# A change to a kernel

A Trainium2 kernel in raw Bass. Each change is traced through the code before it is run; then its result is given, and at the end why.

## The inputs

The reference program's inputs, by name, type and shape:

~~~text
x: float32 [8, 512, 1024]
cond_2048: float32 [8, 1024]
L0_cond_Wq: float32 [16, 512, 32]
L0_cond_Wk: float32 [16, 512, 32]
L0_cond_Wv: float32 [16, 512, 32]
L0_cond_Wo: float32 [512, 512]
L1_cond_coupling: float32 [1024, 1024]
L1_cond_bias: float32 [1024]
~~~

## The kernel

This version passes the check below.

~~~python
import concourse.bass as bass
from concourse import mybir
from contextlib import ExitStack
import struct
F32 = mybir.dt.float32
F16 = mybir.dt.float16
I32 = mybir.dt.int32
ALU = mybir.AluOpType
ACT = mybir.ActivationFunctionType
AX = mybir.AxisListType
P = 128
B = 8
T = 512
N = 1024
NC = N // P
KT = T // P
DK = 32
VROW = 2 * DK
COLS = NC * B
BANK = 512
NBANK = 8
HALVES = N // BANK
TILES = BANK // P
MASKED = -1e30
DT, EPS, ALPHA, BETA, CLAMP = 0.01, 0.08, 0.7, 0.8, 20.0
SHIFT = ALPHA / BETA
STAGES = 4
STEPS = T
RISE = DT / 2 * EPS
STEP = [DT / 2, DT / 2, DT, DT / 6]
THIRD = 5592405 / 2 ** 24
G1 = [1 - BETA * RISE, 1.0, 0.0]
G2 = [1 - BETA * RISE * G1[0], -BETA * RISE * G1[1], 1.0]
G3 = [1 - 2 * BETA * RISE * G2[0], -2 * BETA * RISE * G2[1], -2 * BETA * RISE * G2[2]]
P_SUM = [(k == 0) + 2 * G1[k] + 2 * G2[k] + G3[k] for k in range(3)]
Q_SUM = [-DT * RISE * G2[0], 1 - DT * RISE * G2[1], 2 - DT * RISE * G2[2]]
def single(x):
    return struct.unpack("f", struct.pack("f", x))[0]
CURVE = single(-STEP[3] / 3)
OFFSET = single((STEP[3] + THIRD) / CURVE)
Q_STEP = [single(THIRD * Q_SUM[1]), single(Q_SUM[2] / Q_SUM[1])]
Q_KEPT = 1 - THIRD - Q_STEP[0] * Q_STEP[1] - (CURVE * OFFSET - STEP[3] - THIRD)
P_ALL = 1 + P_SUM[2]
CHUNKS = [(0, 3), (3, 8)]
NCH = len(CHUNKS)
ORDER = [(0, 0), (0, 1), (1, 0), (1, 1)]
PARTS = 2
FIRST, REST = range(PARTS)
SQ = 32
STRIPS = P // SQ
ROWS = PARTS * B
PE_STAGES = 2
UNROLLED = 2
TANH_SCALE = 4096.0
COUP_EXP = 14
DRIVE_LOADS = 8
MATRICES = 4
FILLED = MATRICES + 8
STORE_STEPS = 32
def build(nc, x, x_pt, cond, cond_p, wq, wk, wv, wo, coupling_t, bias_p, out_pt):
    ctx = ExitStack()
    with ctx:
        def sb(name, shape, dt=F32):
            return ctx.enter_context(nc.sbuf_tensor(name, shape, dt))
        def sem(name):
            return ctx.enter_context(nc.semaphore(name))
        drive = sb("drive", [P, T + 2, COLS])
        steps = drive[:, 1:1 + T, :]
        drive_cols = drive[:, :, :].rearrange("p t c -> p (t c)")
        coup = sb("coup", [P, NC, PARTS, STRIPS, NC, SQ], F16)
        tanh_parts = sb("tanh_parts", [P, 2, NC, ROWS], F16)
        turned_sums = sb("turned_sums", [P, NC, SQ])
        xb = sb("xb", [P, KT, N])
        w_qkv = sb("w_qkv", [P, KT, 3 * DK])
        q_aug = sb("q_aug", [P, N])
        k_aug = sb("k_aug", [P, N])
        head_t = sb("head_t", [P, BANK])
        wo_sum = sb("wo_sum", [P, T])
        mask_v = sb("mask_v", [P, N])
        mask_bc = mask_v[0:DK + 1, :]
        v_t = mask_v[VROW:VROW + DK, :]
        v_sb = sb("v_sb", [P, NC, DK])
        stack_sum = v_sb[:, 0:STRIPS, :]
        probs = sb("probs", [P, 2, N])
        probs_t = sb("probs_t", [P, NC, BANK])
        neg_max = sb("neg_max", [P, NC])
        row_sum = sb("row_sum", [P, NC])
        inv_sum = sb("inv_sum", [P, NC])
        row_scale = sb("row_scale", [P, NC])
        ident = sb("ident", [P, P])
        stack = sb("stack", [P, P // DK, DK])
        ones_row = sb("ones_row", [1, P])
        col_max = sb("col_max", [P, NC])
        all_max = sb("all_max", [P, 1])
        top = sb("top", [1, 1])
        power = sb("power", [P, 1])
        inv_power = sb("inv_power", [P, 1])
        coup_scale = sb("coup_scale", [P, 1])
        cond_sb = sb("cond_sb", [P, NC, B])
        bias_sb = sb("bias_sb", [P, NC])
        step_scale = sb("step_scale", [P, STAGES])
        states = iter(range(0, KT * N, COLS))
        def state():
            first = next(states)
            return xb[:, :, :].rearrange("p c n -> p (c n)")[:, first:first + COLS]
        q_st = [state() for s in range(STAGES)]
        q_raw = state()
        tanh_sb = state()
        square = state()
        square0 = state()
        cubic = state()
        base = state()
        z = state()
        z2 = state()
        z3 = state()
        z_first_part = state()
        forecast = state()
        drive_step = state()
        less_q = state()
        tanh_hat = state()
        p_st = state()
        p_raw = state()
        bias_b = state()
        drive_b = state()
        drive_p = state()
        g0 = state()
        y = state()
        y_less = state()
        q_share = state()
        rise = state()
        q_sum = [state() for k in range(3)]
        p_sum = [state() for k in range(4)]
        z_rest = state()
        ps = ctx.enter_context(nc.psum_tensor("ps", [P, NBANK, BANK], F32))
        score_ps = [ps[:, 0:2, :].rearrange("p a n -> p (a n)"), ps[:, 2:4, :].rearrange("p a n -> p (a n)")]
        turn_ps = [ps[:, 4, :], ps[:, 5, :]]
        head_ps = ps[:, 6, :]
        out_ps = [ps[:, 7, :], ps[:, 6, :]]
        qkv_ps = score_ps[0]
        small_ps = ps[:, 7, :]
        coup_loaded = [sem(f"coup_loaded{c}") for c in range(NC)]
        consts_loaded = sem("consts_loaded")
        wo_loaded = sem("wo_loaded")
        drive_loaded = sem("drive_loaded")
        x_loaded = sem("x_loaded")
        mask_loaded = sem("mask_loaded")
        stored = sem("stored")
        pool_ready = sem("pool_ready")
        stack_ready = sem("stack_ready")
        wo_summed = sem("wo_summed")
        wo_ready = sem("wo_ready")
        maxes_ready = sem("maxes_ready")
        max_turned = sem("max_turned")
        top_ready = sem("top_ready")
        max_spread = sem("max_spread")
        scale_ready = sem("scale_ready")
        coup_high = sem("coup_high")
        coup_low = sem("coup_low")
        setup = sem("setup")
        qkv_done = sem("qkv_done")
        q_ready = sem("q_ready")
        k_ready = sem("k_ready")
        v_copied = sem("v_copied")
        mask_row_ready = sem("mask_row_ready")
        v_turned = sem("v_turned")
        v_ready = sem("v_ready")
        scores_done = sem("scores_done")
        max_ready = sem("max_ready")
        probs_ready = sem("probs_ready")
        turned = [sem("turned0"), sem("turned1")]
        turned_copied = [sem("turned_copied0"), sem("turned_copied1")]
        head_done = sem("head_done")
        head_ready = sem("head_ready")
        inv_ready = sem("inv_ready")
        row_scale_ready = sem("row_scale_ready")
        out_done = sem("out_done")
        out_added = sem("out_added")
        product_done = [sem(f"product_done{j}") for j in range(NCH)]
        product_turned = [sem(f"product_turned{j}") for j in range(NCH)]
        q_next = [sem(f"q_next{j}") for j in range(NCH)]
        tanh_ready = [sem(f"tanh_ready{j}") for j in range(NCH)]
        first_ready = [sem(f"first_ready{j}") for j in range(NCH)]
        rest_ready = [sem(f"rest_ready{j}") for j in range(NCH)]
        start_ready = sem("start_ready")
        start_done = sem("start_done")
        start_turned = sem("start_turned")
        forecast_ready = sem("forecast_ready")
        hat_ready = sem("hat_ready")
        square_ready = sem("square_ready")
        cubic_ready = sem("cubic_ready")
        base_ready = sem("base_ready")
        z_ready = sem("z_ready")
        z_rest_ready = sem("z_rest_ready")
        p_ready = sem("p_ready")
        q_share_ready = sem("q_share_ready")
        clipped = sem("clipped")
        traced = sem("traced")
        drive_p_ready = sem("drive_p_ready")
        def cols(t, blocks):
            return t[:, B * blocks[0]:B * blocks[1]]
        def by_block(t, blocks):
            return cols(t, blocks).rearrange("p (c b) -> p c b", b=B)
        def product(stage, j):
            w = CHUNKS[j][1] - CHUNKS[j][0]
            return ps[:, NCH * (stage % 2) + j, 0:w * SQ]
        def turned_sum(j, part):
            return turned_sums[:, CHUNKS[j][0]:CHUNKS[j][1], B * part:B * (part + 1)]
        def first_sums():
            return turned_sums[:, :, B * FIRST:B * (FIRST + 1)]
        def all_blocks(t):
            return t.rearrange("p (c b) -> p c b", b=B)
        def tanh_part(parity, j, part):
            return tanh_parts[:, parity, CHUNKS[j][0]:CHUNKS[j][1], B * part:B * (part + 1)]
        def coup_stage(c):
            first = T - (NC - c) * N // COLS
            return steps[:, first:first + N // COLS, :].rearrange("p t c -> p (t c)")
        def coup_strip(c, g):
            return coup_stage(c).rearrange("p (c g i) -> p g c i", g=STRIPS, i=SQ)[:, g, :, :]
        def wait_if_any(engine, semaphore, count):
            if not (isinstance(count, int) and count == 0):
                engine.wait_ge(semaphore, count)
        block = ctx.enter_context(nc.Block())
        @block.sync
        def _(sp):
            for i, w in enumerate((wq, wk, wv)):
                sp.dma_start(w_qkv[:, :, DK * i:DK * (i + 1)],
                             w.rearrange("(c p) d -> p c d", p=P)).then_inc(consts_loaded, 16)
            sp.dma_start(cond_sb[:, :, :], cond_p).then_inc(consts_loaded, 16)
            sp.dma_start(bias_sb[:, :], bias_p).then_inc(consts_loaded, 16)
            def load(b):
                wait_if_any(sp, qkv_done, b)
                sp.dma_start(xb[:, :, :], x[bass.ds(b, 1), :, :].rearrange("o (c p) n -> p (o c) n", p=P))\
                  .then_inc(x_loaded, 16)
                wait_if_any(sp, k_ready, b)
                wait_if_any(sp, mask_row_ready, b)
                sp.dma_start(mask_bc[:, :], cond[bass.ds(b, 1), :].broadcast_to([DK + 1, N]))\
                  .then_inc(mask_loaded, 16)
            load(0)
            for c in range(NC):
                sp.dma_start(coup_stage(c), coupling_t[P * c:P * (c + 1), :]).then_inc(coup_loaded[c], 16)
            for i in range(DRIVE_LOADS):
                if i == DRIVE_LOADS - DRIVE_LOADS // 4:
                    sp.wait_ge(coup_high, NC)
                    sp.wait_ge(coup_low, NC)
                s = slice(i * T // DRIVE_LOADS, (i + 1) * T // DRIVE_LOADS)
                sp.dma_start(steps[:, s, :], x_pt[:, s, :]).then_inc(drive_loaded, 16)
            with sp.Fori(1, B) as b:
                load(b)
            with sp.Fori(0, T // STORE_STEPS) as i:
                sp.wait_ge(traced, i * STORE_STEPS + (1 + STORE_STEPS))
                sp.dma_start(out_pt[:, bass.ds(i * STORE_STEPS, STORE_STEPS), :],
                             steps[:, bass.ds(i * STORE_STEPS, STORE_STEPS), :]).then_inc(stored, 16)
            sp.wait_ge(stored, 16 * (T // STORE_STEPS))
        @block.gpsimd
        def _(pool):
            nc.gpsimd.memset(ident[:, :], 0.0).then_inc(pool_ready, 1)
            pool.wait_ge(pool_ready, 1)
            nc.gpsimd.memset(stack[:, :, :], 0.0).then_inc(pool_ready, 1)
            pool.wait_ge(pool_ready, 2)
            nc.gpsimd.affine_select(out=ident[:, :], in_=ident[:, :], compare_op=ALU.not_equal, fill=1.0,
                                    base=0, pattern=[[-1, P]], channel_multiplier=1).then_inc(pool_ready, 1)
            pool.wait_ge(pool_ready, 3)
            nc.gpsimd.affine_select(out=stack[:, :, :], in_=stack[:, :, :], compare_op=ALU.not_equal,
                                    fill=1.0, base=0, pattern=[[-DK, P // DK], [-1, DK]],
                                    channel_multiplier=1).then_inc(pool_ready, 1)
            fills = [(wo_sum[:, :], 0.0), (ones_row[:, :], 1.0), (head_t[:, :], 0.0),
                     (q_aug[:, :], 0.0), (k_aug[:, :], 0.0), (q_aug[DK:DK + 1, :], 1.0),
                     (drive[:, 0, :], 0.0), (drive[:, 1 + T, :], 0.0)]
            for i, (buffer, value) in enumerate(fills):
                pool.wait_ge(pool_ready, 4 + i)
                nc.gpsimd.memset(buffer, value).then_inc(pool_ready, 1)
        @block.scalar
        def _(act):
            act.dma_start(probs[:, :, :].rearrange("p a (c n) -> p (a c) n", n=T),
                          wo.rearrange("(c p) n -> p c n", p=P)).then_inc(wo_loaded, 16)
            def copy_turned(b, t):
                act.wait_ge(turned[1], b * NC + (t + 1))
                q0 = P * (t % TILES)
                if t % TILES == 0:
                    wait_if_any(act, head_done, b * HALVES + t // TILES)
                nc.scalar.activation(probs_t[:, 4:8, q0:q0 + P],
                                     turn_ps[1].rearrange("p (k q) -> p k q", q=P), ACT.Copy)\
                  .then_inc(turned_copied[1], 1)
            def copy_q_v(b):
                act.wait_ge(qkv_done, b + 1)
                nc.scalar.activation(q_aug[0:DK, :], qkv_ps[0:DK, :], ACT.Copy).then_inc(q_ready, 1)
                nc.scalar.activation(v_t[:, :], qkv_ps[2 * DK:3 * DK, :], ACT.Copy).then_inc(v_copied, 1)
            def copy_head(b, half):
                act.wait_ge(head_done, b * HALVES + (half + 1))
                wait_if_any(act, out_done, b * NC + TILES * half)
                nc.scalar.activation(head_t[:, :], head_ps, ACT.Copy).then_inc(head_ready, 1)
            def attend(b, more):
                for t in range(NC):
                    act.wait_ge(max_ready, b * NC + (t + 1))
                    if t < 2:
                        wait_if_any(act, turned[1], b * NC)
                    else:
                        act.wait_ge(turned[1], b * NC + (t - 1))
                    nc.scalar.activation(probs[:, t % 2, :], score_ps[t % 2], ACT.Exp,
                                         bias=neg_max[:, t:t + 1],
                                         accum_out=row_sum[:, t:t + 1]).then_inc(probs_ready, 1)
                    if t == TILES + 1:
                        copy_head(b, 0)
                    if t >= 1:
                        copy_turned(b, t - 1)
                if more:
                    copy_q_v(b + 1)
                copy_turned(b, NC - 1)
                copy_head(b, 1)
            act.wait_ge(pool_ready, FILLED)
            copy_q_v(0)
            act.wait_ge(scale_ready, 1)
            for c in range(NC):
                for g in range(STRIPS):
                    last = nc.scalar.activation(coup[:, c, 0, g, :, :], coup_strip(c, g), ACT.Copy,
                                                scale=coup_scale[:, 0:1])
                last.then_inc(coup_high, 1)
            attend(0, True)
            with act.Fori(1, B - 1) as b:
                attend(b, True)
            attend(B - 1, False)
            def tanh(q, j, count):
                act.wait_ge(q_next[j], count)
                nc.scalar.activation(cols(tanh_sb, CHUNKS[j]), cols(q, CHUNKS[j]), ACT.Tanh)\
                  .then_inc(tanh_ready[j], 1)
            def first_part_as_now(parity, j, count):
                act.wait_ge(tanh_ready[j], count)
                nc.scalar.activation(tanh_part(parity, j, FIRST), by_block(tanh_sb, CHUNKS[j]), ACT.Copy,
                                     scale=TANH_SCALE).then_inc(first_ready[j], 1)
            def first_part_from_forecast(parity, factor, forecasts, made):
                act.wait_ge(forecast_ready, forecasts)
                nc.scalar.activation(tanh_hat[:, :], forecast[:, :], ACT.Tanh, scale=factor)\
                  .then_inc(hat_ready, 1)
                act.wait_ge(hat_ready, forecasts)
                act.wait_ge(rest_ready[NCH - 1], made)
                for j in range(NCH):
                    nc.scalar.activation(tanh_part(parity, j, FIRST), by_block(tanh_hat, CHUNKS[j]), ACT.Copy,
                                         scale=TANH_SCALE).then_inc(first_ready[j], 1)
            for j in range(NCH):
                tanh(q_st[0], j, 1)
            for j in range(NCH):
                act.wait_ge(tanh_ready[j], 1)
                nc.scalar.activation(tanh_part(1, j, FIRST), by_block(tanh_sb, CHUNKS[j]), ACT.Copy,
                                     scale=TANH_SCALE).then_inc(start_ready, 1)
            for j in range(NCH):
                first_part_as_now(0, j, 1)
            nc.scalar.activation(square[:, :], q_st[0][:, :], ACT.Square).then_inc(square_ready, 1)
            with act.Fori(1, 1 + STAGES * STEPS, STAGES * UNROLLED) as now:
                for u in range(STAGES * UNROLLED):
                    s = u % STAGES
                    following = (s + 1) % STAGES
                    parity = following % 2
                    made = act.snap(now + 1)
                    q = q_st[following] if following else q_raw
                    for j in range(NCH):
                        tanh(q, j, made)
                        if following % 2 == 1:
                            first_part_as_now(parity, j, made)
                    if following == 0:
                        act.wait_ge(clipped, act.snap(now >> 2))
                    nc.scalar.activation(square[:, :], q_st[following][:, :], ACT.Square).then_inc(square_ready, 1)
                    if following % 2 == 1:
                        first_part_from_forecast(1 - parity, 2.0 if following == 1 else 1.5, act.snap(made >> 1), made)
                    if s == 0:
                        nc.scalar.activation(q_share[:, :], q_st[0][:, :], ACT.Copy, scale=Q_KEPT)\
                          .then_inc(q_share_ready, STAGES)
                    now = made
        @block.tensor
        def _(pe):
            pe.wait_ge(stack_ready, 1)
            pe.wait_ge(wo_loaded, 16)
            wo_rows = probs[:, :, :].rearrange("p a (c n) -> p (a c) n", n=T)
            for c in range(KT):
                last = nc.tensor.matmul(head_ps, stack_sum[:, :, :].rearrange("p g d -> p (g d)"), wo_rows[:, c, :],
                                        start=(c == 0), stop=(c == KT - 1))
            last.then_inc(wo_summed, 1)
            def scores(b, t):
                if t == 1:
                    wait_if_any(pe, probs_ready, b * NC)
                if t >= 2:
                    pe.wait_ge(probs_ready, b * NC + (t - 1))
                for h in range(HALVES):
                    last = nc.tensor.matmul(score_ps[t % 2][:, BANK * h:BANK * (h + 1)],
                                            q_aug[:, P * t:P * (t + 1)], k_aug[:, BANK * h:BANK * (h + 1)],
                                            start=True, stop=True)
                last.then_inc(scores_done, 1)
            def turn(b, t):
                pe.wait_ge(probs_ready, b * NC + (t + 1))
                for h in range(2):
                    if t == 0 and h == 0:
                        pe.wait_ge(v_ready, b + 1)
                    elif t == 0:
                        wait_if_any(pe, turned_copied[h], b * NC)
                    else:
                        pe.wait_ge(turned_copied[h], b * NC + t)
                    for k in range(4):
                        kb = 4 * h + k
                        last = nc.tensor.transpose(turn_ps[h][:, P * k:P * (k + 1)],
                                                   probs[:, t % 2, P * kb:P * (kb + 1)], ident[:, :])
                    last.then_inc(turned[h], 1)
            def head(b, half):
                for h in range(2):
                    pe.wait_ge(turned_copied[h], b * NC + TILES * (half + 1))
                if half == 0:
                    wait_if_any(pe, out_added, b * NC)
                else:
                    pe.wait_ge(out_added, b * NC + TILES)
                for k in range(NC):
                    g = k % STRIPS
                    last = nc.tensor.matmul(head_ps[DK * g:DK * (g + 1), :], v_sb[:, k, :], probs_t[:, k, :],
                                            start=(k < STRIPS), stop=(k >= NC - STRIPS),
                                            tile_position=(0, DK * g), skip_group_check=True)
                last.then_inc(head_done, 1)
            def output(b, t):
                pe.wait_ge(head_ready, b * HALVES + (t // TILES + 1))
                if t % TILES >= 2:
                    pe.wait_ge(out_added, b * NC + (t - 1))
                q0 = P * (t % TILES)
                nc.tensor.matmul(out_ps[t % 2], head_t[:, q0:q0 + P], wo_sum[:, :], start=True, stop=True)\
                  .then_inc(out_done, 1)
            def project(b):
                pe.wait_ge(x_loaded, b * 16 + 16)
                if not isinstance(b, int) or b > 0:
                    pe.wait_ge(probs_ready, b * NC - 1)
                for h in range(HALVES):
                    for c in range(KT):
                        last = nc.tensor.matmul(qkv_ps[0:3 * DK, BANK * h:BANK * (h + 1)], w_qkv[:, c, :],
                                                xb[:, c, BANK * h:BANK * (h + 1)],
                                                start=(c == 0), stop=(c == KT - 1))
                last.then_inc(qkv_done, 1)
            def attend(b, more):
                pe.wait_ge(v_copied, b + 1)
                wait_if_any(pe, turned_copied[0], b * NC)
                pe.wait_ge(q_ready, b + 1)
                pe.wait_ge(k_ready, b + 1)
                pe.wait_ge(mask_row_ready, b + 1)
                scores(b, 0)
                for c in range(NC):
                    last = nc.tensor.transpose(turn_ps[0][:, DK * c:DK * (c + 1)],
                                               v_t[:, P * c:P * (c + 1)],
                                               ident[VROW:VROW + DK, VROW:VROW + DK])
                last.then_inc(v_turned, 1)
                for t in range(1, NC):
                    scores(b, t)
                    if t == TILES + 1:
                        head(b, 0)
                    turn(b, t - 1)
                    if t > TILES + 1:
                        output(b, t - TILES - 2)
                if more:
                    project(b + 1)
                turn(b, NC - 1)
                for t in range(2, TILES):
                    output(b, t)
                head(b, 1)
                for t in range(TILES, NC):
                    output(b, t)
            pe.wait_ge(consts_loaded, 16 * 5)
            project(0)
            pe.wait_ge(maxes_ready, 2)
            pe.wait_ge(pool_ready, FILLED)
            nc.tensor.transpose(small_ps[0:1, 0:P], all_max[:, :], ident[:, :]).then_inc(max_turned, 1)
            pe.wait_ge(top_ready, 1)
            nc.tensor.matmul(small_ps[:, 0:1], ones_row[:, :], top[:, :], start=True, stop=True)\
              .then_inc(max_spread, 1)
            pe.wait_ge(wo_ready, 1)
            attend(0, True)
            with pe.Fori(1, B - 1) as b:
                attend(b, True)
            attend(B - 1, False)
            def products(s, kj, j, begins, ends):
                n0, n1 = CHUNKS[j]
                for k in range(*CHUNKS[kj]):
                    for part in range(PARTS):
                        for g in range(STRIPS):
                            last = nc.tensor.matmul(
                                product(s, j)[SQ * g:SQ * g + ROWS, :],
                                tanh_parts[:, s % 2, k, :],
                                coup[:, k, part, g, n0:n1, :].rearrange("p c i -> p (c i)"),
                                start=begins and k == CHUNKS[kj][0] and part == 0,
                                stop=ends and k == CHUNKS[kj][1] - 1 and part == PARTS - 1,
                                tile_position=(0, SQ * g), skip_group_check=True)
                return last
            pe.wait_ge(start_ready, NCH + 1)
            for kj, j in ORDER:
                last = products(1, kj, j, kj == 0, kj == NCH - 1)
            last.then_inc(start_done, 1)
            with pe.Fori(1, 1 + STAGES * STEPS, PE_STAGES) as now:
                for s in range(PE_STAGES):
                    seen = [False] * NCH
                    left = [NCH] * NCH
                    for place, (kj, j) in enumerate(ORDER):
                        if not seen[kj]:
                            pe.wait_ge(first_ready[kj], now)
                            pe.wait_ge(rest_ready[kj], now)
                            seen[kj] = True
                        left[j] -= 1
                        last = products(s, kj, j, left[j] == NCH - 1, left[j] == 0)
                        if left[j] == 0:
                            last.then_inc(product_done[j], 1)
                        if place == len(ORDER) // 2:
                            after = pe.snap(now + 1)
                    now = after
        @block.vector
        def _(dve):
            V = nc.vector
            def axpy(out, a, factor, c, op1=ALU.add):
                return V.scalar_tensor_tensor(out=out, in0=a, scalar=factor, in1=c, op0=ALU.mult, op1=op1)
            dve.wait_ge(pool_ready, MATRICES)
            for g in range(STRIPS):
                last = V.tensor_reduce(stack_sum[:, g, :], stack[:, :, :].rearrange("p i d -> p d i"), AX.X, ALU.add)
            last.then_inc(stack_ready, 1)
            dve.wait_ge(wo_summed, 1)
            dve.wait_ge(pool_ready, MATRICES + 1)
            V.tensor_copy(wo_sum[:, :], head_ps).then_inc(wo_ready, 1)
            def row_max(b, t):
                dve.wait_ge(scores_done, b * NC + (t + 1))
                V.tensor_reduce(neg_max[:, t:t + 1], score_ps[t % 2], AX.X, ALU.max, negate=True)\
                 .then_inc(max_ready, 1)
            def copy_turned_low(b, t):
                dve.wait_ge(turned[0], b * NC + (t + 1))
                q0 = P * (t % TILES)
                if t % TILES == 0:
                    wait_if_any(dve, head_done, b * HALVES + t // TILES)
                V.tensor_copy(probs_t[:, 0:4, q0:q0 + P], turn_ps[0].rearrange("p (k q) -> p k q", q=P))\
                 .then_inc(turned_copied[0], 1)
            def scale_rows(b, half):
                r = slice(TILES * half, TILES * (half + 1))
                dve.wait_ge(probs_ready, b * NC + TILES * (half + 1))
                V.reciprocal(inv_sum[:, r], row_sum[:, r]).then_inc(inv_ready, 1)
                dve.wait_ge(inv_ready, b * HALVES + (half + 1))
                V.tensor_tensor(row_scale[:, r].rearrange("p (c o) -> p c o", o=1),
                                inv_sum[:, r].rearrange("p (c o) -> p c o", o=1),
                                cond_sb[:, r, bass.ds(b, 1)], ALU.mult).then_inc(row_scale_ready, 1)
            def add_output(b, t):
                dve.wait_ge(out_done, b * NC + (t + 1))
                dve.wait_ge(row_scale_ready, b * HALVES + (t // TILES + 1))
                column = steps[:, :, bass.ds(b + B * t, 1)].rearrange("p t o -> p (t o)")
                axpy(column, out_ps[t % 2], row_scale[:, t:t + 1], column).then_inc(out_added, 1)
            dve.wait_ge(consts_loaded, 16 * 5)
            dve.wait_ge(pool_ready, FILLED)
            def scale_k(b):
                dve.wait_ge(qkv_done, b + 1)
                dve.wait_ge(mask_loaded, b * 16 + 16)
                axpy(k_aug[0:DK, :], qkv_ps[DK:2 * DK, :], DK ** -0.5, mask_bc[0:DK, :], ALU.mult)\
                    .then_inc(k_ready, 1)
                V.tensor_scalar(k_aug[DK:DK + 1, :], mask_bc[DK:DK + 1, :], -MASKED, MASKED, ALU.mult, ALU.add)\
                 .then_inc(mask_row_ready, 1)
            def attend(b, more):
                dve.wait_ge(v_turned, b + 1)
                V.tensor_copy(v_sb[:, :, :].rearrange("p c d -> p (c d)"), turn_ps[0][:, 0:NC * DK])\
                 .then_inc(v_ready, 1)
                for t in range(NC):
                    row_max(b, t)
                    if t >= 1:
                        copy_turned_low(b, t - 1)
                    if t == TILES + 1:
                        scale_rows(b, 0)
                    if t > TILES + 1:
                        if isinstance(b, int) and b == 0:
                            dve.wait_ge(drive_loaded, 16 * DRIVE_LOADS)
                        add_output(b, t - TILES - 2)
                if more:
                    scale_k(b + 1)
                copy_turned_low(b, NC - 1)
                for t in range(2, TILES):
                    add_output(b, t)
                scale_rows(b, 1)
                for t in range(TILES, NC):
                    add_output(b, t)
            for c in range(NC):
                dve.wait_ge(coup_loaded[c], 16)
                last = V.tensor_reduce(col_max[:, c:c + 1], coup_stage(c), AX.X, ALU.max,
                                       apply_absolute_value=True)
            last.then_inc(maxes_ready, 1)
            dve.wait_ge(maxes_ready, 1)
            V.tensor_reduce(all_max[:, :], col_max[:, :], AX.X, ALU.max).then_inc(maxes_ready, 1)
            scale_k(0)
            dve.wait_ge(max_turned, 1)
            V.tensor_reduce(top[:, :], small_ps[0:1, 0:P], AX.X, ALU.max).then_inc(top_ready, 1)
            dve.wait_ge(max_spread, 1)
            V.tensor_scalar(all_max[:, :], small_ps[:, 0:1], 2.0 ** -100, 2.0 ** 100, ALU.max, ALU.min)\
             .then_inc(setup, 1)
            dve.wait_ge(setup, 1)
            V.tensor_scalar(power[:, :].bitcast(I32), all_max[:, :].bitcast(I32), 0x7f800000, None,
                            ALU.bitwise_and).then_inc(setup, 1)
            dve.wait_ge(setup, 2)
            V.reciprocal(inv_power[:, :], power[:, :]).then_inc(setup, 1)
            dve.wait_ge(setup, 3)
            V.tensor_scalar(coup_scale[:, :], inv_power[:, :], 2.0 ** COUP_EXP, None, ALU.mult)\
             .then_inc(scale_ready, 1)
            for s in range(STAGES):
                last = V.tensor_scalar(step_scale[:, s:s + 1], power[:, :], 2.0 ** -COUP_EXP,
                                       STEP[s] / TANH_SCALE, ALU.mult, ALU.mult)
            last.then_inc(setup, 1)
            dve.wait_ge(scale_ready, 1)
            for c in range(NC):
                dve.wait_ge(coup_high, c + 1)
                for g in range(STRIPS):
                    last = V.scalar_tensor_tensor(out=coup[:, c, 1, g, :, :], in0=coup_strip(c, g),
                                                  scalar=coup_scale[:, 0:1], in1=coup[:, c, 0, g, :, :],
                                                  op0=ALU.mult, op1=ALU.subtract)
                last.then_inc(coup_low, 1)
            attend(0, True)
            with dve.Fori(1, B - 1) as b:
                attend(b, True)
            attend(B - 1, False)
            V.memset(ps[:, 0:2 * NCH, :].rearrange("p a n -> p (a n)"), 0.0)
            V.memset(tanh_parts[:, 1, :, B * REST:B * (REST + 1)], 0.0).then_inc(start_ready, 1)
            V.tensor_copy(q_st[0][:, :], cond_sb[:, :, :].rearrange("p c b -> p (c b)"))
            V.tensor_scalar(p_st[:, :], cond_sb[:, :, :].rearrange("p c b -> p (c b)"), -SHIFT, None, ALU.add)
            V.memset(z[:, :], 0.0).then_inc(setup, 1)
            dve.wait_ge(setup, 5)
            for c in range(NC):
                last = V.tensor_scalar(cols(bias_b, (c, c + 1)), cols(z, (c, c + 1)), bias_sb[:, c:c + 1],
                                       -SHIFT, ALU.add, ALU.add)
            last.then_inc(setup, 1)
            dve.wait_ge(setup, 6)
            for j in range(NCH):
                V.engine_nop().then_inc(q_next[j], 1)
            V.tensor_tensor(drive_b[:, :], steps[:, 0, :], bias_b[:, :], ALU.add).then_inc(setup, 1)
            dve.wait_ge(setup, 7)
            V.tensor_tensor(drive_p[:, :], drive_b[:, :], p_st[:, :], ALU.subtract).then_inc(setup, 1)
            def turn_product(s, j, now):
                dve.wait_ge(product_done[j], now)
                V.transpose(turned_sums[:, CHUNKS[j][0]:CHUNKS[j][1], :].rearrange("p c r -> p (c r)"),
                            product(s, j)).then_inc(product_turned[j], 1)
            def q_of(s, j, now):
                if j == 0:
                    dve.wait_ge(base_ready, now)
                dve.wait_ge(product_turned[j], now)
                out = q_st[s + 1] if s + 1 < STAGES else q_raw
                axpy(by_block(out, CHUNKS[j]), turned_sum(j, REST), step_scale[:, s:s + 1],
                     by_block(base, CHUNKS[j])).then_inc(q_next[j], 1)
            def rest_of(parity, j, made):
                dve.wait_ge(tanh_ready[j], made)
                axpy(tanh_part(parity, j, REST), by_block(tanh_sb, CHUNKS[j]), TANH_SCALE,
                     tanh_part(1 - parity, j, FIRST), ALU.subtract).then_inc(rest_ready[j], 1)
            def cubic_of(stage, made):
                dve.wait_ge(square_ready, made)
                V.scalar_tensor_tensor(out=cubic[:, :], in0=square[:, :], scalar=-3.0 if stage < 3 else OFFSET,
                                       in1=q_st[stage][:, :], op0=ALU.add, op1=ALU.mult)\
                 .then_inc(cubic_ready, 1)
            def base_of(stage, made):
                dve.wait_ge(cubic_ready, made)
                axpy(base[:, :], cubic[:, :], -STEP[stage] / 3 if stage < 3 else CURVE, z_first_part[:, :]).then_inc(base_ready, 1)
            def with_first_part(stage, out, z_of_stage):
                return axpy(all_blocks(out), first_sums(), step_scale[:, stage:stage + 1], all_blocks(z_of_stage))
            def z_of_first(now=None):
                if now is not None:
                    dve.wait_ge(drive_p_ready, now)
                return axpy(z[:, :], drive_p[:, :], DT / 2, q_st[0][:, :])
            def z_of_second():
                axpy(z2[:, :], g0[:, :], -DT / 2 * RISE, z[:, :])
            def y_of():
                axpy(y[:, :], drive_p[:, :], DT, q_st[0][:, :])
            def y_less_g0():
                axpy(y_less[:, :], g0[:, :], -DT * RISE * G1[0], y[:, :])
            def z_of_third():
                axpy(z3[:, :], rise[:, :], -DT * RISE * G1[1], y_less[:, :])
            def rise_of_first():
                V.tensor_tensor(rise[:, :], q_st[1][:, :], q_st[0][:, :], ALU.subtract)
            def q_sum_g0():
                axpy(q_sum[0][:, :], g0[:, :], Q_SUM[0] / (DT / 2), drive_p[:, :])
            def q_sum_r1():
                axpy(q_sum[1][:, :], q_sum[0][:, :], DT / 2 / Q_SUM[1], rise[:, :])
            def q_sum_r2():
                axpy(q_sum[2][:, :], q_st[2][:, :], Q_STEP[1], q_sum[1][:, :])
            def z_without_last(now):
                dve.wait_ge(q_share_ready, now)
                axpy(z_rest[:, :], q_sum[2][:, :], Q_STEP[0], q_share[:, :]).then_inc(z_rest_ready, STAGES)
            def forecast_third(made):
                dve.wait_ge(q_next[NCH - 1], made)
                axpy(forecast[:, :], q_st[0][:, :], -0.5, q_st[1][:, :]).then_inc(forecast_ready, 1)
            def drive_step_of(at):
                V.tensor_tensor(drive_step[:, :], drive_cols[:, bass.ds(at + COLS, COLS)],
                                drive_cols[:, bass.ds(at, COLS)], ALU.subtract)
            def less_q_of():
                axpy(less_q[:, :], drive_step[:, :], DT, q_st[0][:, :], ALU.subtract)
            def forecast_first(made):
                dve.wait_ge(q_next[NCH - 1], made)
                axpy(forecast[:, :], less_q[:, :], 1 / 3, q_st[3][:, :]).then_inc(forecast_ready, 1)
            def g0_of():
                axpy(g0[:, :], p_st[:, :], -BETA, q_st[0][:, :])
            def p_sum_g0():
                axpy(p_sum[0][:, :], g0[:, :], P_SUM[0] / P_ALL, q_st[0][:, :], ALU.subtract)
            def p_sum_r1():
                axpy(p_sum[1][:, :], rise[:, :], P_SUM[1] / P_ALL, p_sum[0][:, :])
            def p_sum_q2():
                axpy(p_sum[2][:, :], q_st[2][:, :], P_SUM[2] / P_ALL, p_sum[1][:, :])
            def p_sum_q3():
                axpy(p_sum[3][:, :], q_st[3][:, :], 1 / P_ALL, p_sum[2][:, :])
            def p_next():
                axpy(p_raw[:, :], p_sum[3][:, :], DT / 6 * EPS * P_ALL, p_st[:, :])
            def clip_p():
                V.tensor_scalar(p_st[:, :], p_raw[:, :], -CLAMP - SHIFT, CLAMP - SHIFT, ALU.max, ALU.min)\
                 .then_inc(p_ready, STAGES)
            def look_ahead(at):
                V.tensor_tensor(drive_b[:, :], drive_cols[:, bass.ds(at, COLS)], bias_b[:, :], ALU.add)
            def drive_less_p(now):
                dve.wait_ge(p_ready, now)
                V.tensor_tensor(drive_p[:, :], drive_b[:, :], p_st[:, :], ALU.subtract)\
                 .then_inc(drive_p_ready, STAGES)
            def clip_q(made):
                dve.wait_ge(q_next[NCH - 1], made)
                V.tensor_scalar(q_st[0][:, :], q_raw[:, :], -CLAMP, CLAMP, ALU.max, ALU.min)\
                 .then_inc(clipped, 1)
            def trace(at):
                at = drive_cols[:, bass.ds(at, COLS)]
                V.tensor_tensor(at, at, q_st[0][:, :], ALU.add).then_inc(traced, 1)
            dve.wait_ge(setup, 8)
            z_of_first().then_inc(setup, 1)
            for j in range(NCH):
                dve.wait_ge(start_ready, NCH + 1)
                rest_of(0, j, 1)
            cubic_of(0, 1)
            dve.wait_ge(start_done, 1)
            for j in range(NCH):
                last = V.transpose(turned_sums[:, CHUNKS[j][0]:CHUNKS[j][1], :].rearrange("p c r -> p (c r)"),
                                   product(1, j))
            last.then_inc(start_turned, 1)
            dve.wait_ge(setup, 9)
            dve.wait_ge(start_turned, 1)
            with_first_part(0, z_first_part, z).then_inc(setup, 1)
            dve.wait_ge(setup, 10)
            base_of(0, 1)
            g0_of()
            def stage(s, now):
                following = (s + 1) % STAGES
                parity = following % 2
                made = after(now)
                turn_product(s, 0, now)
                if s == 0:
                    y_of()
                if s == 1:
                    p_sum_g0()
                if s == 2:
                    q_sum_r2()
                if s == 3:
                    look_ahead((now + STAGES) * (COLS // STAGES))
                q_of(s, 0, now)
                if s == 0:
                    z_of_second()
                if s == 1:
                    z_of_third()
                if s == 2:
                    p_sum_q2()
                if s == 3:
                    p_next()
                turn_product(s, 1, now)
                rest_of(parity, 0, made)
                q_of(s, 1, now)
                if s == 0:
                    q_sum_g0()
                    y_less_g0()
                if s == 1:
                    q_sum_r1()
                    drive_step_of((now + 2) * (COLS // STAGES))
                if s == 2:
                    z_without_last(now)
                    trace((now - 3) * (COLS // STAGES))
                if s == 3:
                    clip_p()
                    clip_q(made)
                    drive_less_p(now)
                rest_of(parity, 1, made)
                if s == 0:
                    forecast_third(made)
                    with_first_part(1, z_first_part, z2)
                    cubic_of(1, made)
                    rise_of_first()
                    base_of(1, made)
                if s == 1:
                    with_first_part(2, z_first_part, z3)
                    cubic_of(2, made)
                    p_sum_r1()
                    base_of(2, made)
                    less_q_of()
                if s == 2:
                    forecast_first(made)
                    dve.wait_ge(z_rest_ready, now)
                    with_first_part(3, z_first_part, z_rest)
                    cubic_of(3, made)
                    p_sum_q3()
                    base_of(3, made)
                if s == 3:
                    z_of_first(now).then_inc(z_ready, STAGES)
                    g0_of()
                    dve.wait_ge(z_ready, now)
                    with_first_part(0, z_first_part, z)
                    cubic_of(0, made)
                    base_of(0, made)
                return made
            def after(now):
                return now + 1 if isinstance(now, int) else dve.snap(now + 1)
            def steps_until(now):
                return now // STAGES if isinstance(now, int) else dve.snap(now >> 2)
            order = [(s + 1) % STAGES for s in range(STAGES)] * UNROLLED
            stage(0, 1)
            with dve.Fori(2, 2 + STAGES * (STEPS - UNROLLED), STAGES * UNROLLED) as now:
                for s in order:
                    now = stage(s, now)
            now = 2 + STAGES * (STEPS - UNROLLED)
            for s in order[:-1]:
                now = stage(s, now)
            trace(STEPS * COLS)
def kernel(x, cond_2048, L0_cond_Wq, L0_cond_Wk, L0_cond_Wv, L0_cond_Wo, L1_cond_coupling, L1_cond_bias):
    import numpy as np
    import concourse.bacc as bacc
    from concourse.bass_utils import run_bass_kernel_spmd
    x, cond, coupling, bias = (np.asarray(a) for a in (x, cond_2048, L1_cond_coupling, L1_cond_bias))
    arrays = {
        "x": x,
        "x_pt": x.reshape(B, T, NC, P).transpose(3, 1, 2, 0).reshape(P, T, COLS),
        "cond": cond,
        "cond_p": cond.reshape(B, NC, P).transpose(2, 1, 0),
        "wq": np.asarray(L0_cond_Wq)[1],
        "wk": np.asarray(L0_cond_Wk)[1],
        "wv": np.asarray(L0_cond_Wv)[1],
        "wo": np.asarray(L0_cond_Wo),
        "coupling_t": coupling.T,
        "bias_p": bias.reshape(NC, P).T,
    }
    arrays = {k: np.ascontiguousarray(a) for k, a in arrays.items()}
    nc = bacc.Bacc("TRN2", target_bir_lowering=False, num_devices=1,
                   dynamic_dma_scratch_size=1024)
    args = [nc.dram_tensor(f"in_{k}", a.shape, mybir.dt.from_np(a.dtype), kind="ExternalInput").ap()
            for k, a in arrays.items()]
    out = nc.dram_tensor("out_pt", (P, T, COLS), F32, kind="ExternalOutput").ap()
    build(nc, *args, out)
    r = run_bass_kernel_spmd(nc, [{f"in_{k}": a for k, a in arrays.items()}], core_ids=[0])
    got = np.asarray(r.results[0]["out_pt"])
    return np.ascontiguousarray(got.reshape(P, T, NC, B).transpose(3, 1, 2, 0).reshape(B, T, N))
~~~

## The check

Each version is built for the chip and then run in the instruction-level simulator with its race detector on. The run must end, and the outputs must be finite and agree with the reference within bounds. A version can fail by a data race, a semaphore race, a deadlock, NaN or inf, wrong values, a read of memory that it has not written, or a refusal by the build. The simulator fills memory that was never written with NaN and refuses most reads of bytes that still belong to an earlier tile.

## Change 1, to the kernel above

~~~diff
--- before.py
+++ after.py
@@ -40,7 +40,7 @@
 OFFSET = single((STEP[3] + THIRD) / CURVE)
 Q_STEP = [single(THIRD * Q_SUM[1]), single(Q_SUM[2] / Q_SUM[1])]
 Q_KEPT = 1 - THIRD - Q_STEP[0] * Q_STEP[1] - (CURVE * OFFSET - STEP[3] - THIRD)
-P_ALL = 1 + P_SUM[2]
+P_SHARES = [P_SUM[0], -1 - P_SUM[1] - P_SUM[2], P_SUM[1], P_SUM[2]]
 CHUNKS = [(0, 3), (3, 8)]
 NCH = len(CHUNKS)
 ORDER = [(0, 0), (0, 1), (1, 0), (1, 1)]
@@ -49,7 +49,7 @@
 SQ = 32
 STRIPS = P // SQ
 ROWS = PARTS * B
-PE_STAGES = 2
+PE_STAGES = STAGES
 UNROLLED = 2
 TANH_SCALE = 4096.0
 COUP_EXP = 14
@@ -129,7 +129,12 @@
         q_share = state()
         rise = state()
         q_sum = [state() for k in range(3)]
-        p_sum = [state() for k in range(4)]
+        p_half = state()
+        p_shares = []
+        for k in range(len(P_SHARES)):
+            first = next(states)
+            next(states)
+            p_shares.append(xb[:, :, :].rearrange("p c n -> p (c n)")[:, first:first + P])
         z_rest = state()
         ps = ctx.enter_context(nc.psum_tensor("ps", [P, NBANK, BANK], F32))
         score_ps = [ps[:, 0:2, :].rearrange("p a n -> p (a n)"), ps[:, 2:4, :].rearrange("p a n -> p (a n)")]
@@ -192,12 +197,17 @@
         z_ready = sem("z_ready")
         z_rest_ready = sem("z_rest_ready")
         p_ready = sem("p_ready")
+        p_shares_ready = sem("p_shares_ready")
+        p_summed = sem("p_summed")
+        p_raw_ready = sem("p_raw_ready")
+        zero_ready = sem("zero_ready")
         q_share_ready = sem("q_share_ready")
         clipped = sem("clipped")
         traced = sem("traced")
         drive_p_ready = sem("drive_p_ready")
         def cols(t, blocks):
             return t[:, B * blocks[0]:B * blocks[1]]
+        p_sum = ps[:, 2 * NCH, 0:COLS]
         def by_block(t, blocks):
             return cols(t, blocks).rearrange("p (c b) -> p c b", b=B)
         def product(stage, j):
@@ -481,6 +491,10 @@
                                 stop=ends and k == CHUNKS[kj][1] - 1 and part == PARTS - 1,
                                 tile_position=(0, SQ * g), skip_group_check=True)
                 return last
+            def share_of_p(k, state_of):
+                return nc.tensor.matmul(p_sum, p_shares[k], state_of[:, :], start=(k == 0),
+                                        stop=(k == len(P_SHARES) - 1), skip_group_check=True)
+            pe.wait_ge(p_shares_ready, 1)
             pe.wait_ge(start_ready, NCH + 1)
             for kj, j in ORDER:
                 last = products(1, kj, j, kj == 0, kj == NCH - 1)
@@ -500,6 +514,14 @@
                             last.then_inc(product_done[j], 1)
                         if place == len(ORDER) // 2:
                             after = pe.snap(now + 1)
+                    if s == 0:
+                        pe.wait_ge(base_ready, now)
+                        share_of_p(0, g0)
+                        share_of_p(1, q_st[0])
+                    if s == 1:
+                        share_of_p(2, q_st[1])
+                    if s == 2:
+                        share_of_p(3, q_st[2]).then_inc(p_summed, STAGES)
                     now = after
         @block.vector
         def _(dve):
@@ -605,6 +627,9 @@
             with dve.Fori(1, B - 1) as b:
                 attend(b, True)
             attend(B - 1, False)
+            for k, share in enumerate(P_SHARES):
+                last = V.tensor_scalar(p_shares[k], ident[:, :], share, None, ALU.mult)
+            last.then_inc(p_shares_ready, 1)
             V.memset(ps[:, 0:2 * NCH, :].rearrange("p a n -> p (a n)"), 0.0)
             V.memset(tanh_parts[:, 1, :, B * REST:B * (REST + 1)], 0.0).then_inc(start_ready, 1)
             V.tensor_copy(q_st[0][:, :], cond_sb[:, :, :].rearrange("p c b -> p (c b)"))
@@ -641,8 +666,10 @@
                 V.scalar_tensor_tensor(out=cubic[:, :], in0=square[:, :], scalar=-3.0 if stage < 3 else OFFSET,
                                        in1=q_st[stage][:, :], op0=ALU.add, op1=ALU.mult)\
                  .then_inc(cubic_ready, 1)
-            def base_of(stage, made):
+            def base_of(stage, made, linear=None):
                 dve.wait_ge(cubic_ready, made)
+                if linear is not None:
+                    dve.wait_ge(zero_ready, linear)
                 axpy(base[:, :], cubic[:, :], -STEP[stage] / 3 if stage < 3 else CURVE, z_first_part[:, :]).then_inc(base_ready, 1)
             def with_first_part(stage, out, z_of_stage):
                 return axpy(all_blocks(out), first_sums(), step_scale[:, stage:stage + 1], all_blocks(z_of_stage))
@@ -682,17 +709,13 @@
                 axpy(forecast[:, :], less_q[:, :], 1 / 3, q_st[3][:, :]).then_inc(forecast_ready, 1)
             def g0_of():
                 axpy(g0[:, :], p_st[:, :], -BETA, q_st[0][:, :])
-            def p_sum_g0():
-                axpy(p_sum[0][:, :], g0[:, :], P_SUM[0] / P_ALL, q_st[0][:, :], ALU.subtract)
-            def p_sum_r1():
-                axpy(p_sum[1][:, :], rise[:, :], P_SUM[1] / P_ALL, p_sum[0][:, :])
-            def p_sum_q2():
-                axpy(p_sum[2][:, :], q_st[2][:, :], P_SUM[2] / P_ALL, p_sum[1][:, :])
-            def p_sum_q3():
-                axpy(p_sum[3][:, :], q_st[3][:, :], 1 / P_ALL, p_sum[2][:, :])
+            def p_without_last(now):
+                dve.wait_ge(p_summed, now)
+                axpy(p_half[:, :], p_sum, DT / 6 * EPS, p_st[:, :])
             def p_next():
-                axpy(p_raw[:, :], p_sum[3][:, :], DT / 6 * EPS * P_ALL, p_st[:, :])
-            def clip_p():
+                axpy(p_raw[:, :], q_st[3][:, :], DT / 6 * EPS, p_half[:, :]).then_inc(p_raw_ready, STAGES)
+            def clip_p(now):
+                dve.wait_ge(p_raw_ready, now)
                 V.tensor_scalar(p_st[:, :], p_raw[:, :], -CLAMP - SHIFT, CLAMP - SHIFT, ALU.max, ALU.min)\
                  .then_inc(p_ready, STAGES)
             def look_ahead(at):
@@ -732,21 +755,17 @@
                 turn_product(s, 0, now)
                 if s == 0:
                     y_of()
-                if s == 1:
-                    p_sum_g0()
                 if s == 2:
                     q_sum_r2()
                 if s == 3:
-                    look_ahead((now + STAGES) * (COLS // STAGES))
+                    p_without_last(now)
                 q_of(s, 0, now)
                 if s == 0:
                     z_of_second()
                 if s == 1:
                     z_of_third()
-                if s == 2:
-                    p_sum_q2()
                 if s == 3:
-                    p_next()
+                    look_ahead((now + STAGES) * (COLS // STAGES))
                 turn_product(s, 1, now)
                 rest_of(parity, 0, made)
                 q_of(s, 1, now)
@@ -760,9 +779,9 @@
                     z_without_last(now)
                     trace((now - 3) * (COLS // STAGES))
                 if s == 3:
-                    clip_p()
+                    p_next()
                     clip_q(made)
-                    drive_less_p(now)
+                    clip_p(now)
                 rest_of(parity, 1, made)
                 if s == 0:
                     forecast_third(made)
@@ -773,7 +792,6 @@
                 if s == 1:
                     with_first_part(2, z_first_part, z3)
                     cubic_of(2, made)
-                    p_sum_r1()
                     base_of(2, made)
                     less_q_of()
                 if s == 2:
@@ -781,15 +799,15 @@
                     dve.wait_ge(z_rest_ready, now)
                     with_first_part(3, z_first_part, z_rest)
                     cubic_of(3, made)
-                    p_sum_q3()
                     base_of(3, made)
                 if s == 3:
+                    drive_less_p(now)
+                    g0_of()
                     z_of_first(now).then_inc(z_ready, STAGES)
-                    g0_of()
+                    cubic_of(0, made)
                     dve.wait_ge(z_ready, now)
-                    with_first_part(0, z_first_part, z)
-                    cubic_of(0, made)
-                    base_of(0, made)
+                    with_first_part(0, z_first_part, z).then_inc(zero_ready, STAGES)
+                    base_of(0, made, now)
                 return made
             def after(now):
                 return now + 1 if isinstance(now, int) else dve.snap(now + 1)
~~~

### Trace

1. The diff, in order.
- `P_ALL` goes and `P_SHARES` (4 factors) comes. `PE_STAGES` goes from 2 to 4.
- Four `p_sum` SBUF states become `p_half` plus four [128,128] `p_shares` in `xb`.
- Semaphores `p_shares_ready`, `p_summed`, `p_raw_ready`, `zero_ready` are new. `p_sum` is now `ps[:, 4, 0:64]`.
- PE gains `share_of_p`, a wait on `p_shares_ready`, and four matmuls in s = 0, 1, 2 that read `g0`, `q_st[0]`, `q_st[1]`, `q_st[2]`.
- DVE fills `p_shares`. `base_of` gains a `zero_ready` wait. `p_without_last` reads PSUM, `p_next` and `clip_p` change, and the old p sums go.
- `look_ahead`, `clip_p`, `drive_less_p`, `g0_of` and `cubic_of(0)` move within stage 3.

2. Algebra: is the sum the same? Old: g0·P0 − q0·(1+P2) + (q1−q0)·P1 + q2·P2 + q3. New: shares P0 on g0, −1−P1−P2 on q0, P1 on q1, P2 on q2, with q3 added in `p_next`. The outer factor stays DT/6·EPS. Equal.

3. Space in `xb`: 4·1024/64 = 64 states. Used: 4 q_st, 24 singles, 3 q_sum, p_half, 8 for the shares, z_rest = 41. It fits.
Who last reads those bytes? `project(7)` does, and DVE passed `qkv_done` 8 in `scale_k(7)` before it fills the shares. `ident` is guarded by `pool_ready`. PE waits `p_shares_ready` 1.

4. Operand legality: lhsT is [128,128] fp32 in SBUF, rhs is [128,64], and the output is 64 fp32 in one PSUM bank. The Trainium skill's PSUM page limits one matmul output to a bank, and this one keeps to it. The DVE read in `p_without_last` takes one PSUM tensor input, which is legal.

5. Bank 4: does anything else use it? `product` uses 2·(stage%2)+j, so banks 0 to 3. Bank 4 was `turn_ps[0]`; its last reader is DVE's `copy_turned_low(7, 7)`, before `p_shares_ready`. ACT's reads of the turned blocks are of bank 5. The Trainium skill's PSUM page says `first_mm` clears bits of its own bank over the written quadrants, so product groups in other banks do not break the p group left open from s=0 to s=2. Closed.

6. PE loop: `Fori(1, 2049, 4)` gives 512 trips, now = 1, 5, ..., 2045. s=0 meets 1, 5, ..., and DVE's `stage(0, 1)` agrees. Parity s%2 for s=2 and 3 equals that of 0 and 1. At now=3, `p_summed` becomes 4 and DVE stage 3 at now=4 waits for 4; the last wait is 2048 after 512 increments of 4. Counts agree.

7. `q_st[1]` at now=2: PE has passed `rest_ready[0]` and `rest_ready[1]` ≥ 2. `rest_of` waits `tanh_ready[j]` ≥ 2, and ACT's tanh waits `q_next[j]` ≥ 2, so both chunks are written. `q_st[2]` at now=3 follows in the same way with 3. `q_st[0]` at now=1 is ready well before the starting tanh; at now=5 `base_ready` ≥ 5 lies behind `cubic_of(0, 5)`, hence behind the square, hence behind `clipped` 1.

8. Overwrites: `g0` and `q_st[0]` are rewritten in stage 3, after `dve.wait_ge(p_summed, now)`. `q_st[1]` and `q_st[2]` are rewritten later still. Bank 4 is restarted at now=5 behind `base_ready` 5, which is issued after `p_without_last` at now=4. The increment is on an in-order DVE instruction behind that read. Closed.

9. `g0` before PE's read, middle trip: at now=4 DVE issues `drive_less_p`, `g0_of()`, `z_of_first`, `cubic_of(0, made)`, `with_first_part`, then `base_of(0, made, now)`, which takes `base_ready` to 5. PE at now=5 waits `base_ready` ≥ 5. `g0_of` stands before the signalling instruction on the strict-FIFO queue, and intermediate waits separate them. The trip at 2045 is the same with 2045.

10. `g0`, first trip: does the same order hold in the prologue? The lines, untouched by the diff, are `dve.wait_ge(setup, 10)`, `base_of(0, 1)`, `g0_of()`. `base_of(0, 1)` raises `base_ready` to 1. `g0_of()` comes after it and has no increment.
PE at now=1, s=0 runs its products, then `pe.wait_ge(base_ready, now)` with now=1, then `share_of_p(0, g0)`. The wait is met by `base_of(0, 1)`, which precedes the write of `g0`.

11. Is there another edge from that write to the read? PE's waits up to that point are `p_shares_ready` 1, `start_ready` 3, `first_ready[0]`, `first_ready[1]`, `rest_ready[0]`, `rest_ready[1]` all ≥ 1, and `base_ready` 1.
`rest_of(0, j, 1)` is issued before `cubic_of(0, 1)`, hence before `g0_of()`. `first_ready` comes from ACT's `first_part_as_now(0, j, 1)`, which depends on nothing DVE does after the initial q. The first DVE signal after `g0_of()` is `product_turned[0]` in `stage(0, 1)`, which PE never waits on; `q_next` reaches PE only through count 2, which is asked for at now=2.
Nothing orders the write of `g0` before the read at now=1.

12. Would timing hide it? The 128 product matmuls of stage 0 come before the share, and `g0_of` is a short operation on 64 columns, so the value read is likely the intended one. That is a matter of speed only; no wait carries it, and a detector that asks for an ordering finds none.

13. Remaining stage 3 places. `p_next` adds `p_raw_ready` 4 at now=4 and `clip_p` waits 4. `p_ready` is followed by `drive_less_p`, which adds `drive_p_ready`, and `z_of_first` waits for it. `z` is guarded by `z_ready`, `z_first_part` by `zero_ready`, `cubic` by `cubic_ready`. `look_ahead` is issued ahead of the second `turn_product`, and the second `q_of` waits for its `product_turned[1]` before `drive_less_p`. `p_half` too is written ahead of that second turn, which `q_of` waits for before `p_next`.

14. Deadlock: PE's s=0 wait needs only `base_of(0, now)`, which depends on earlier products. `p_summed` at now=3 needs PE work for stages already fed. No cycle.

15. Weighing: numbers, space, PSUM bank and counts hold. The one fault is in the prologue, where `base_ready` 1 precedes `g0_of()` while PE uses it as the signal for `g0`. It exists on every run, as a write and read of the same SBUF bytes without order. The forecast is a data race on `g0` at the first trip; a pass would need the detector to accept the timing.

Verdict before the run: it fails with a data race (chance of passing: 8 in 100).

### Result

The version failed with a data race.

~~~text
RaceCondition: Single-core race (core 0)
READ(xb) without proper synchronization with prior op WRITE(xb) which is DVE instruction #333, but this READ is only synchronized with DVE instructions through #332.
Prior Instruction I-2198 : DVE TensorScalarPtr out=[dt.float32@xb_set+1472:[[4096, 128], [1, 64]]] in=[dt.float32@xb_set+1152:[[4096, 128], [1, 64]], -0.8, dt.float32@xb_set:[[4096, 128], [1, 64]]] op0=AluOpType.mult reverse0=False op1=AluOpType.add reverse1=False apply_transpose=False is_tensor_scalar_addr=False is_scalar_tensor_tensor=True is_tensor_tensor_scan=False negate_second_output=False 
Current Instruction I-1348 :  PE Matmult wait:S[base_ready]>=R[PE_PE___fori_1210_i_snap_1213] out=[dt.float32@ps_set+2048:[[4096, 128], [1, 64]]] in=[dt.float32@xb_set+1472:[[4096, 128], [1, 64]], dt.float32@xb_set+2048:[[4096, 128], [1, 128]]] start_tensor_calc=True stop_tensor_calc=False tile_size=(128, 128) tile_position=(0, 0) 
~~~

## Trying a fix

Steps 10 and 11 found it. The WRITE, DVE #333 with -0.8 at `xb_set+1472`, is the prologue's `g0_of()`; the PE Matmult I-1348 is `share_of_p(0, g0)`, covered through #332, `base_of(0, 1)`. The write must precede the `base_ready` signal.

~~~diff
--- before.py
+++ after.py
@@ -747,6 +747,6 @@
             with_first_part(0, z_first_part, z).then_inc(setup, 1)
             dve.wait_ge(setup, 10)
+            g0_of()
             base_of(0, 1)
-            g0_of()
             def stage(s, now):
                 following = (s + 1) % STAGES
~~~

With `g0_of()` ahead of `base_of(0, 1)`, `base_ready` 1 covers the write of `g0`, as `base_ready` 5 already does in stage 3. Its inputs `p_st` and `q_st[0]` lie behind earlier `setup` waits, and no count or space changes. DVE's first read of `g0`, in `z_of_second`, still follows the `product_turned[0]` wait. The remaining risk is a fault that the early stop hid, in the reordered stage 3 or the matmul sums; the counts and overwrites there appear closed. Chance of passing: 90 in 100.

The patched version passed the check.

The pass confirms that the swap closes the race on `g0` and that the reordered stage 3 and the matmul sums hold under this check; the patched version was not run on a chip. The patch cures the fault and keeps the whole change. It gives up only the prologue's order, in which `base_of(0, 1)` signalled before `g0_of()` ran. An increment on `g0_of()` with its own PE wait would also serve.

## Why change 1 failed

Of the signalling engine's own work, a semaphore count covers only what it issued up to the increment that meets the wait. This follows from the in-order DVE queue and from the increment's place on `base_of`.

In the passing kernel the old prologue order was harmless, because only DVE reads `g0` there, and its first read, in `z_of_second`, follows the `product_turned[0]` wait.

On a chip the missing edge is real: the Trainium skill's architecture page calls unsynchronized access by two engines a real hazard.

The trace in hindsight. The trace's forecast was right, and by the true cause. Step 10 decided it, and step 11 ruled out the other edges; both hold.

Recounted, the 41 states in step 3, the 512 trips and last wait of 2048 in step 6, and the 128 product matmuls in step 12 hold too. Step 12's timing remark is a guess, and the result settles that the detector does not accept timing. The pass of the patched version supports the closings of steps 5 to 9, 13 and 14 under this check.

To carry over. When a buffer that one engine kept to itself gains a reader on another engine behind an existing semaphore, check that the write precedes the increment that meets each wait, in the prologue as well as in the loop.
